# A change to a kernel

A Trainium2 kernel in Tile for eight cores. Each change is traced through the code before it is run; then its result is given, and at the end why.

## The reference

~~~python
import numpy as np
import jax
import jax.numpy as jnp
def _softmax(x, axis=-1):
    return jax.nn.softmax(x, axis=axis)
def _gelu(x):
    return jax.nn.gelu(x, approximate=True)
def _silu(x):
    return jax.nn.silu(x)
def _sigmoid(x):
    return jax.nn.sigmoid(x)
def _layernorm(x, axis=-1, eps=1e-05):
    m = jnp.mean(x, axis=axis, keepdims=True)
    v = jnp.var(x, axis=axis, keepdims=True)
    return (x - m) / jnp.sqrt(v + eps)
def _scatter_add(tgt, idx, src, axis=0):
    return tgt.at[idx].add(src)
def _segment_sum(src, seg, n):
    return jax.ops.segment_sum(src, seg, n)
kernel_name = 'mk_prb_d1_jaxref_r4_ac90a2'
def setup_float32(seed: int=0):
    np.random.seed(seed)
    _w = jnp.asarray
    def _L0_attn_setup():
        import jax, jax.numpy as jnp
        import numpy as np
        EMBED_DIM = 256
        NUM_HEADS = 16
        HEAD_DIM = EMBED_DIM // NUM_HEADS
        B, T = (2, 512)
        key = jax.random.key(0)
        ks = jax.random.split(key, 7)
        s = 0.02
        return {'x': jax.random.normal(ks[0], (B, T, EMBED_DIM), dtype=jnp.float32), 'Wq': jax.random.normal(ks[1], (EMBED_DIM, EMBED_DIM), dtype=jnp.float32) * s, 'bq': jax.random.normal(ks[2], (EMBED_DIM,), dtype=jnp.float32) * s, 'Wkv': jax.random.normal(ks[3], (2 * HEAD_DIM, EMBED_DIM), dtype=jnp.float32) * s, 'bkv': jax.random.normal(ks[4], (2 * HEAD_DIM,), dtype=jnp.float32) * s, 'Wo': jax.random.normal(ks[5], (EMBED_DIM, EMBED_DIM), dtype=jnp.float32) * s, 'bo': jax.random.normal(ks[6], (EMBED_DIM,), dtype=jnp.float32) * s}
    _L0_attn_in = _L0_attn_setup()
    def _L0_ffn_setup():
        import jax, jax.numpy as jnp
        import numpy as np
        from jax import lax
        TOP_K = 1
        key = jax.random.key(0)
        ks = jax.random.split(key, 9)
        B, N, C = (4, 512, 256)
        E, L, R = (6, 100, 16)
        return {'feats': jax.random.normal(ks[0], (B, N, C), jnp.float32), 'A': jax.random.normal(ks[1], (E, L, R), jnp.float32) * 0.05, 'B': jax.random.normal(ks[2], (E, R, C), jnp.float32) * 0.05, 'w_gate': jax.random.normal(ks[3], (C, E), jnp.float32) * 0.02, 'wt_w': jax.random.normal(ks[4], (C, C), jnp.float32) * (1.0 / np.sqrt(C)), 'wt_b': jax.random.normal(ks[5], (C,), jnp.float32) * 0.01, 'wd_w': jax.random.normal(ks[6], (C, C), jnp.float32) * (1.0 / np.sqrt(C)), 'wd_b': jax.random.normal(ks[7], (C,), jnp.float32) * 0.01, 'scale': jnp.full((1,), 0.001, jnp.float32)}
    _L0_ffn_in = _L0_ffn_setup()
    _d = {'L0_attn_x': _L0_attn_in['x'], 'L0_attn_Wq': _L0_attn_in['Wq'], 'L0_attn_bq': _L0_attn_in['bq'], 'L0_attn_Wkv': _L0_attn_in['Wkv'], 'L0_attn_bkv': _L0_attn_in['bkv'], 'L0_attn_Wo': _L0_attn_in['Wo'], 'L0_attn_bo': _L0_attn_in['bo'], 'L0_ffn_A': _L0_ffn_in['A'], 'L0_ffn_B': _L0_ffn_in['B'], 'L0_ffn_w_gate': _L0_ffn_in['w_gate'], 'L0_ffn_wt_w': _L0_ffn_in['wt_w'], 'L0_ffn_wt_b': _L0_ffn_in['wt_b'], 'L0_ffn_wd_w': _L0_ffn_in['wd_w'], 'L0_ffn_wd_b': _L0_ffn_in['wd_b'], 'L0_ffn_scale': _L0_ffn_in['scale']}
    _x0 = _d['L0_attn_x']
    _d['L0_attn_x'] = jax.random.normal(jax.random.fold_in(jax.random.key(0), 1), (16, 512, 256), dtype=_x0.dtype)
    del _x0
    return _d
def reference_float32(L0_attn_x, L0_attn_Wq, L0_attn_bq, L0_attn_Wkv, L0_attn_bkv, L0_attn_Wo, L0_attn_bo, L0_ffn_A, L0_ffn_B, L0_ffn_w_gate, L0_ffn_wt_w, L0_ffn_wt_b, L0_ffn_wd_w, L0_ffn_wd_b, L0_ffn_scale):
    def _L0_attn_ref(x, Wq, bq, Wkv, bkv, Wo, bo):
        import jax, jax.numpy as jnp
        import numpy as np
        EMBED_DIM = 256
        NUM_HEADS = 16
        HEAD_DIM = EMBED_DIM // NUM_HEADS
        B, T = (2, 512)
        bsz, tgt_len, _ = x.shape
        scaling = HEAD_DIM ** (-0.5)
        q = (jnp.einsum('bte,oe->bto', x, Wq) + bq) * scaling
        kv = jnp.einsum('bte,oe->bto', x, Wkv) + bkv
        k, v = (kv[..., :HEAD_DIM], kv[..., HEAD_DIM:])
        qr = q.reshape(bsz, NUM_HEADS * tgt_len, HEAD_DIM)
        attn_weights = jnp.einsum('brd,bsd->brs', qr, k)
        attn_probs = jax.nn.softmax(attn_weights, axis=-1)
        attn_output = jnp.einsum('brs,bsd->brd', attn_probs, v)
        attn_output = attn_output.reshape(bsz, NUM_HEADS, tgt_len, HEAD_DIM)
        attn_output = attn_output.transpose(0, 2, 1, 3).reshape(bsz, tgt_len, EMBED_DIM)
        out = jnp.einsum('bte,oe->bto', attn_output, Wo) + bo
        return out
    def _L0_ffn_ref(feats, A, B, w_gate, wt_w, wt_b, wd_w, wd_b, scale):
        import jax, jax.numpy as jnp
        import numpy as np
        from jax import lax
        TOP_K = 1
        Bsz, N, C = feats.shape
        x = feats.reshape(-1, C)
        n = x.shape[0]
        logits = x @ w_gate
        top_vals, top_idx = lax.top_k(logits, TOP_K)
        top_g = jax.nn.softmax(top_vals, axis=-1)
        gates = jnp.zeros_like(logits).at[jnp.arange(n)[:, None], top_idx].set(top_g)
        tokens = jnp.einsum('elr,erc->elc', A, B)
        attn = jnp.einsum('nc,elc->nel', x, tokens) * C ** (-0.5)
        attn = jax.nn.softmax(attn, axis=-1)
        val = jnp.einsum('elc,dc->eld', tokens, wt_w) + wt_b
        delta_f = jnp.einsum('nel,eld->ned', attn[:, :, 1:], val[:, 1:, :])
        delta = (jnp.einsum('ned,cd->nec', delta_f + x[:, None, :], wd_w) + wd_b) * scale[0]
        combined = jnp.sum(jnp.exp(delta) * gates[:, :, None], axis=1)
        combined = jnp.where(combined == 0, jnp.finfo(jnp.float32).eps, combined)
        out = jnp.log(combined)
        return feats + out.reshape(Bsz, N, C)
    x = L0_attn_x
    xn = _layernorm(x, axis=-1)
    x = x + _L0_attn_ref(xn, L0_attn_Wq, L0_attn_bq, L0_attn_Wkv, L0_attn_bkv, L0_attn_Wo, L0_attn_bo) + _L0_ffn_ref(xn, L0_ffn_A, L0_ffn_B, L0_ffn_w_gate, L0_ffn_wt_w, L0_ffn_wt_b, L0_ffn_wd_w, L0_ffn_wd_b, L0_ffn_scale)
    return x
_drawn_inputs = setup_float32
def setup_float32(seed=0):
    import zlib
    import numpy as np
    out = dict(_drawn_inputs(seed))
    spreads = {}
    factors = {'L0_attn_Wq': 8.0,
     'L0_attn_bq': 8.0,
     'L0_attn_Wkv': 8.0,
     'L0_attn_bkv': 8.0,
     'L0_attn_Wo': 8.0,
     'L0_attn_bo': 5.436,
     'L0_ffn_A': 8.0,
     'L0_ffn_B': 8.0,
     'L0_ffn_w_gate': 8.0,
     'L0_ffn_wt_w': 8.0,
     'L0_ffn_wt_b': 8.0,
     'L0_ffn_wd_w': 8.0,
     'L0_ffn_wd_b': 8.0}
    for name, (base, spread) in spreads.items():
        noise = np.random.default_rng([zlib.crc32(name.encode()), seed]).standard_normal(out[name].shape)
        drawn = base * np.exp(spread * noise) if base else spread * noise
        out[name] = jnp.asarray(drawn.astype(out[name].dtype))
    for name, factor in factors.items():
        out[name] = (out[name] * factor).astype(out[name].dtype)
    return out
def setup_inputs():
    return {k: jnp.asarray(v).astype(jnp.bfloat16) for k, v in setup_float32(0).items()}
def reference(**inputs):
    out = reference_float32(**{k: v.astype(jnp.float32) for k, v in inputs.items()})
    return jax.tree.map(lambda v: v.astype(jnp.bfloat16), out)
~~~

## The kernel

This version passes the check below.

~~~python
from contextlib import ExitStack
from concourse import bass, mybir
from concourse.masks import make_identity
from concourse.kernels.custom_comms.mesh import tile_mesh_allgather_device
from concourse.libnrt import PhysicalAddress, get_dma_mask_from_physical, logical_to_physical_core_id
BF = mybir.dt.bfloat16
F32 = mybir.dt.float32
ALU = mybir.AluOpType
ACTF = mybir.ActivationFunctionType
AX = mybir.AxisListType
SHIFT = 60.0
BIG = float(2**19)
Z_LO, Z_HI = 1e-35, 1e30
LOG_TINY = -103.97208
LOG_EPS = -15.942385
COLS_PER_SLOT = 580.0
def input_shard_spec():
    return {"L0_attn_x": (("core_a", "core_b", "hbm"), None, None)}
def kernel(tc, ins, outs):
    nc = tc.nc
    out = outs[0]
    x = ins["L0_attn_x"]
    with (
        tc.sbuf_pool(name="const", bufs=1) as cp,
        tc.sbuf_pool(name="work", bufs=2) as wp,
        tc.psum_pool(name="psa", bufs=1) as psa,
        tc.psum_pool(name="psb", bufs=1) as psb,
        tc.psum_pool(name="po", bufs=1) as po,
        tc.psum_pool(name="pm", bufs=2) as pm,
        tc.manual_schedule(),
        ExitStack() as stack,
    ):
        every = cp.tile([128, 7, 8, 256], BF, name="every")
        outsb = cp.tile([128, 8, 256], BF, name="outsb")
        xb = [cp.tile([128, 4, 256], BF, name=f"xb{b}") for b in range(2)]
        xv = [x[b].rearrange("(a h t) c -> h a t c", h=4, t=4) for b in range(2)]
        def load(eng, name, shape, src):
            t = cp.tile(shape, BF, name=name)
            eng.dma_start(t[:], src)
            return t
        nc.sync.dma_start(xb[0][:, 0:2], xv[0][:, :, 0:2])
        nc.scalar.dma_start(xb[0][:, 2:4], xv[0][:, :, 2:4])
        kp_ = lambda n: ins[n].rearrange("(k p) e -> p k e", p=128)
        row = lambda ap, n: ap.rearrange("(o c) -> o c", o=1).broadcast_to([n, ap.shape[0]])
        wq = load(nc.sync, "wq", [128, 2, 256], kp_("L0_attn_Wq"))
        wkv = load(nc.scalar, "wkv", [32, 256], ins["L0_attn_Wkv"][:, :])
        nc.scalar.preload_act_table_set("natural_log_exp_and_others")
        braw = cp.tile([32, 4, 16], BF, name="braw")
        nc.sync.dma_start(braw[0:4], ins["L0_attn_bq"].rearrange("(h t d) -> t h d", t=4, d=16))
        nc.sync.dma_start(braw[4:5], ins["L0_attn_bkv"][0:16].rearrange("(o p d) -> p o d", o=1, p=1)
                          .broadcast_to([1, 4, 16]))
        bvb = load(nc.sync, "bvb", [128, 16], row(ins["L0_attn_bkv"][16:32], 128))
        At = load(nc.sync, "At", [100, 6, 16], ins["L0_ffn_A"].rearrange("e l r -> l e r"))
        Bt = load(nc.sync, "Bt", [96, 256], ins["L0_ffn_B"].rearrange("e r c -> (e r) c"))
        wt = load(nc.sync, "wt", [128, 2, 256], kp_("L0_ffn_wt_w"))
        wd = load(nc.sync, "wd", [128, 2, 256], kp_("L0_ffn_wd_w"))
        wo = load(nc.sync, "wo", [128, 2, 256], kp_("L0_attn_Wo"))
        scl = load(nc.sync, "scl", [128, 1], row(ins["L0_ffn_scale"], 128))
        wtb = load(nc.sync, "wtb", [128, 2], ins["L0_ffn_wt_b"].rearrange("(k p) -> p k", p=128))
        wdb = load(nc.sync, "wdb", [1, 256], row(ins["L0_ffn_wd_b"], 1))
        bob = load(nc.sync, "bob", [128, 256], row(ins["L0_attn_bo"], 128))
        nc.sync.dma_start(xb[1][:], xv[1])
        wg = load(nc.sync, "wg", [128, 2, 6], kp_("L0_ffn_w_gate"))
        wz = cp.tile([128, 512], BF, name="wz")
        nc.vector.memset(wz[:], 0.0)
        load_cols = [0.0]
        def free(ap):
            n = 1
            for d in ap.shape[1:]:
                n *= d
            return n
        def mm(o, lhsT, rhs, **kw):
            load_cols[0] += free(rhs) * lhsT.shape[0] / 128 * (0.25 if o.shape[0] == 32 else 1.0)
            nc.tensor.matmul(o, lhsT, rhs, **kw)
        def tr(o, i, idn):
            load_cols[0] += i.shape[0] * i.shape[0] / 128
            nc.tensor.transpose(o, i, idn)
        def keep_warm(o, n):
            for _ in range(n):
                mm(o, wz[:, 0:128], wz[:], start=True, stop=True)
        ident = cp.tile([128, 128], BF, name="ident")
        make_identity(nc, ident[:])
        epsb = cp.tile([128, 1], F32, name="epsb")
        nc.vector.memset(epsb[:], 1e-5)
        wqT = cp.tile([128, 2, 4, 4, 32], BF, name="wqT")
        nc.vector.memset(wqT[:], 0.0)
        wkT = cp.tile([128, 2, 4, 32], BF, name="wkT")
        nc.vector.memset(wkT[:], 0.0)
        bpad = cp.tile([32, 4, 32], BF, name="bpad")
        nc.gpsimd.memset(bpad[:], 0.0)
        nc.gpsimd.memset(bpad[:, :, 16:17], 1.0)
        nc.gpsimd.memset(bpad[0:4, :, 16:17], -4.0 * SHIFT)
        wvT = cp.tile([128, 2, 16], BF, name="wvT")
        vaug = [cp.tile([128, 4, 17], BF, name=f"vaug{b}") for b in range(2)]
        nc.vector.memset(vaug[0][:], 1.0)
        nc.vector.memset(vaug[1][:], 1.0)
        nc.gpsimd.tensor_copy(bpad[0:5, :, 0:16], braw[0:5])
        bmask = cp.tile([96, 6], BF, name="bmask")
        nc.gpsimd.memset(bmask[:], 1.0)
        nc.gpsimd.affine_select(out=bmask[:], in_=bmask[:], compare_op=ALU.is_ge, fill=0.0, base=0,
                                pattern=[[-16, 6]], channel_multiplier=1)
        nc.gpsimd.affine_select(out=bmask[:], in_=bmask[:], compare_op=ALU.is_ge, fill=0.0, base=15,
                                pattern=[[16, 6]], channel_multiplier=-1)
        AI = cp.tile([128, 6, 100], BF, name="AI")
        nc.gpsimd.memset(AI[96:128], 1.0)
        nc.gpsimd.affine_select(out=AI[96:128], in_=AI[96:128], compare_op=ALU.is_equal, fill=0.0, base=0,
                                pattern=[[-1, 6], [0, 100]], channel_multiplier=1)
        nc.gpsimd.affine_select(out=AI[96:128], in_=AI[96:128], compare_op=ALU.not_equal, fill=1.0, base=-6,
                                pattern=[[0, 6], [0, 100]], channel_multiplier=1)
        nzm = cp.tile([120, 5], BF, name="nzm")
        nc.gpsimd.memset(nzm[:], 1.0)
        for e in range(6):
            nc.gpsimd.affine_select(out=nzm[:], in_=nzm[:], compare_op=ALU.not_equal, fill=0.0, base=-100 * e,
                                    pattern=[[120, 5]], channel_multiplier=1)
        GA = cp.tile([120, 5, 104], BF, name="GA")
        nc.gpsimd.memset(GA[:], 1.0)
        BW1 = cp.tile([128, 2, 104], BF, name="BW1")
        nc.gpsimd.memset(BW1[:], 0.0)
        e102 = cp.tile([1, 104], BF, name="e102")
        nc.gpsimd.memset(e102[:], 0.0)
        nc.gpsimd.memset(e102[:, 102:103], 1.0)
        zT = [cp.tile([128, 512], BF, name=f"zT{b}") for b in range(2)]
        ewt = cp.tile([128, 4, 6], F32, name="ewt")
        for e in range(6):
            nc.gpsimd.memset(ewt[:, :, e:e + 1], float(6 - e))
        mbs = cp.tile([128, 4, 8], BF, name="mbs")
        nc.gpsimd.memset(mbs[:], 0.0)
        def mt(shape, dt=F32):
            return pm.tile(shape, dt, name="m", tag="m")
        xn = [cp.tile([128, 4, 256], BF, name=f"xn{b}") for b in range(2)]
        xnT = [cp.tile([128, 2, 4, 128], BF, name=f"xnT{b}") for b in range(2)]
        lnst = [cp.tile([128, 4, 6], F32, name=f"lnst{b}") for b in range(2)]
        lnmv = [cp.tile([128, 4, 2], F32, name=f"lnmv{b}") for b in range(2)]
        lnr = [cp.tile([128, 2, 4], F32, name=f"lnr{b}") for b in range(2)]
        def ln_stats(b, t):
            nc.vector.bn_stats(lnst[b][:, t, :], xb[b][:, t, :])
            nc.vector.bn_aggr(lnmv[b][:, t, :], lnst[b][:, t, :])
        def ln_rstd(b, t0, t1):
            nc.scalar.activation(lnr[b][:, 0, t0:t1], lnmv[b][:, t0:t1, 1], ACTF.Ln, bias=epsb[:])
            nc.scalar.activation(lnr[b][:, 1, t0:t1], lnr[b][:, 0, t0:t1], ACTF.Exp, scale=-0.5)
        def ln_norm(b, t):
            nc.vector.tensor_scalar(xn[b][:, t, :], xb[b][:, t, :], lnmv[b][:, t, 0:1], lnr[b][:, 1, t:t + 1],
                                    ALU.subtract, ALU.mult)
        def ln_T(b, h, copy):
            tp = mt([128, 2, 2, 128], BF)
            for t in range(2):
                for k in range(2):
                    tr(tp[:, k, t, :], xn[b][:, 2 * h + t, k * 128:(k + 1) * 128], ident[:])
            copy(xnT[b][:, :, 2 * h:2 * h + 2, :], tp[:])
        bqT = cp.tile([128, 4], F32, name="bqT")
        bkT = cp.tile([128, 1], F32, name="bkT")
        tqk = {}
        def prep_q_mm():
            tq = tqk[0] = psa.tile([128, 2, 256], BF, name="tq", tag="sa")
            for k in range(2):
                for o in range(2):
                    tr(tq[:, k, o * 128:(o + 1) * 128], wq[:, o, k * 128:(k + 1) * 128], ident[:])
        def prep_q_ev():
            for k in range(2):
                nc.scalar.activation(wqT[:, k, :, :, 0:16],
                                     tqk[0][:, k].rearrange("p (h t d) -> p t h d", t=4, d=16), ACTF.Copy, scale=0.25)
        def prep_kv_mm():
            tk = tqk[1] = psb.tile([128, 2, 32], BF, name="tk", tag="sb")
            for k in range(2):
                tr(tk[:, k, :], wkv[:, k * 128:(k + 1) * 128], ident[0:32, 0:32])
        def prep_kv_ev():
            tk = tqk[1]
            nc.vector.tensor_copy(wkT[:, :, :, 0:16],
                                  tk[:, :, 0:16].rearrange("p k (o d) -> p k o d", o=1).broadcast_to([128, 2, 4, 16]))
            nc.vector.tensor_copy(wvT[:], tk[:, :, 16:32])
        def prep_b():
            tb = psb.tile([128, 32], BF, name="tb", tag="sb")
            tr(tb[:], bpad[:].rearrange("p j d -> p (j d)"), ident[0:32, 0:32])
            nc.vector.tensor_scalar(bqT[:], tb[:, 0:4], 0.25, None, ALU.mult)
            nc.vector.tensor_copy(bkT[:], tb[:, 4:5])
        woT = cp.tile([128, 2, 256], BF, name="woT")
        wdTs = cp.tile([128, 2, 256], BF, name="wdTs")
        wtT = cp.tile([128, 2, 256], BF, name="wtT")
        sclf = cp.tile([128, 1], F32, name="sclf")
        def prep_T(dst, src, scale=None):
            t = mt([128, 2, 256], BF)
            for k in range(2):
                for o in range(2):
                    tr(t[:, k, o * 128:(o + 1) * 128], src[:, o, k * 128:(k + 1) * 128], ident[:])
            if scale is None:
                nc.vector.tensor_copy(dst[:], t[:])
            else:
                nc.vector.tensor_scalar(dst[:], t[:], scale, None, ALU.mult)
        AT = cp.tile([96, 100], BF, name="AT")
        BT = cp.tile([128, 2, 96], BF, name="BT")
        BW = cp.tile([104, 256], BF, name="BW")
        wdbs = cp.tile([1, 256], BF, name="wdbs")
        def prep_A():
            ta = mt([96, 100], BF)
            tr(ta[:], At[:].rearrange("l e r -> l (e r)"), ident[0:100, 0:100])
            nc.vector.tensor_copy(AT[:], ta[:])
            nc.gpsimd.tensor_tensor(AI[0:96], AT[:].rearrange("p (o l) -> p o l", o=1).broadcast_to([96, 6, 100]),
                                    bmask[:].rearrange("p (e o) -> p e o", o=1).broadcast_to([96, 6, 100]), ALU.mult)
        def prep_GA():
            tg = mt([120, 5, 102], BF)
            for i in range(5):
                tr(tg[:, i, :], AI[0:102].rearrange("p e l -> p (e l)")[:, i * 120:(i + 1) * 120],
                                    ident[0:102, 0:102])
            nc.vector.tensor_tensor(GA[:, :, 0:102], tg[:],
                                    nzm[:].rearrange("p (i o) -> p i o", o=1).broadcast_to([120, 5, 102]), ALU.mult)
        def prep_B():
            tb = mt([128, 2, 96], BF)
            for k in range(2):
                tr(tb[:, k, :], Bt[:, k * 128:(k + 1) * 128], ident[0:96, 0:96])
            nc.vector.tensor_copy(BT[:], tb[:])
        def prep_BW1():
            t = mt([128, 2, 96])
            for d in range(2):
                for c in range(2):
                    mm(t[:, d, :], wtT[:, c, d * 128:(d + 1) * 128], BT[:, c, :],
                                     start=c == 0, stop=c == 1)
            nc.vector.tensor_copy(BW1[:, :, 0:96], t[:])
            nc.gpsimd.tensor_copy(BW1[:, :, 96:102],
                                  wtb[:].rearrange("p (k o) -> p k o", o=1).broadcast_to([128, 2, 6]))
            nc.gpsimd.tensor_scalar(wdbs[:], wdb[:], sclf[0:1, :], None, ALU.mult)
        def prep_BW():
            t = mt([104, 256])
            for d in range(2):
                mm(t[:], BW1[:, d, :], wdTs[:, d, :], start=d == 0, stop=False)
            mm(t[:], e102[:], wdbs[:], start=False, stop=True)
            nc.vector.tensor_copy(BW[:], t[:])
        kT = [cp.tile([128, 4, 128], BF, name=f"kT{b}") for b in range(2)]
        def kproj(b, h, act):
            kp = mt([128, 2, 128])
            for k in range(2):
                mm(kp[:].rearrange("p a s -> p (a s)"), wkT[:, k].rearrange("p j d -> p (j d)"),
                                 xnT[b][:, k, 2 * h:2 * h + 2].rearrange("p a s -> p (a s)"), start=k == 0, stop=k == 1)
            if act:
                nc.scalar.activation(kT[b][:, 2 * h:2 * h + 2], kp[:], ACTF.Identity, bias=bkT[:])
            else:
                nc.vector.tensor_scalar(kT[b][:, 2 * h:2 * h + 2], kp[:], bkT[:], None, ALU.add)
        def vproj(b):
            vps = mt([128, 4, 16])
            for c in range(4):
                for k in range(2):
                    mm(vps[:, c, :], xnT[b][:, k, c, :], wvT[:, k, :], start=k == 0, stop=k == 1)
            nc.vector.tensor_tensor(vaug[b][:, :, 0:16], vps[:],
                                    bvb[:].rearrange("p (o d) -> p o d", o=1).broadcast_to([128, 4, 16]), ALU.add)
        qst = {}
        qps = {}
        def qproj(b, tau, split=False):
            qp = qps[b, tau] = mt([128, 512])
            qs = qst[b, tau] = wp.tile([128, 512], BF, name="qs")
            for k in range(2):
                mm(qp[:], wqT[:, k, tau].rearrange("p h d -> p (h d)"),
                   xnT[b][:, k].rearrange("p t (h a) -> p a h t", h=4), start=k == 0, stop=k == 1)
            if split:
                nc.scalar.activation(qs[:, 0:256], qp[:, 0:256], ACTF.Identity, bias=bqT[:, tau:tau + 1])
                nc.vector.tensor_scalar(qs[:, 256:512], qp[:, 256:512], bqT[:, tau:tau + 1], None, ALU.add)
            else:
                nc.vector.tensor_scalar(qs[:], qp[:], bqT[:, tau:tau + 1], None, ALU.add)
        RING = 20
        ring = cp.tile([128, 16, RING, 32], BF, name="ring")
        rzc = cp.tile([128, 136], F32, name="rzc")
        rzall = rzc[:, 0:128].rearrange("p (b t h) -> p b t h", b=2, t=4)
        rzf = rzc[:, 128:136]
        r1 = cp.tile([128, 8, 256], F32, name="r1")
        gb = cp.tile([128, 4, 256], F32, name="gb")
        obs, ons, chs = {}, {}, {}
        budget = [0.0, 0.0]
        qst_started = []
        def scores(unit, wide):
            pool, tag, n = (psa, "sa", 3) if wide else (psb, "sb", 2)
            s = pool.tile([128, n, 512], F32, name=tag, tag=tag)
            budget[0] = max(budget[0] + budget[1] - load_cols[0], -256.0)
            load_cols[0] = 0.0
            if not qst_started:
                qst_started.append(1)
                budget[0] = 512.0
            budget[1] = COLS_PER_SLOT * len(unit)
            while budget[0] >= 256:
                keep_warm(s[:, 0, :], 1)
                budget[0] -= 512
                load_cols[0] -= 512
            for i, (b, tau, c, hq) in enumerate(unit):
                mm(s[:, i, :], kT[b][32 * hq:32 * hq + 32, c, :], qst[b, tau][32 * hq:32 * hq + 32, :],
                   start=True, stop=True)
            m = len(unit)
            b, tau, c, hq = unit[0]
            r = (64 * b + 16 * tau + 4 * c + hq) % RING
            assert r + m <= RING
            nc.scalar.activation(ring[:, :, r:r + m, :].rearrange("p h s a -> p s h a"),
                                 s[:, 0:m].rearrange("p s (h a) -> p s h a", a=32), ACTF.Exp)
        def pv(b, tau, c, h):
            first = c == 0 and h == 0
            if first:
                obs[b, tau] = po.tile([128, 16, 17], F32, name="ob", tag="o")
            r = (64 * b + 16 * tau + 4 * c) % RING
            mm(obs[b, tau][:, h, :], ring[:, h, r:r + 4, :].rearrange("p s a -> p (s a)"), vaug[b][:, c, :],
               start=first, stop=c == 3, skip_group_check=True)
        def norm(b, tau):
            ob = obs[b, tau]
            rz = rzall[:, b, tau, :]
            nc.vector.reciprocal(rz, ob[:, :, 16])
            on = wp.tile([128, 16, 16], BF, name="on")
            nc.vector.tensor_tensor(on[:], ob[:, :, 0:16],
                                    rz.rearrange("p (h o) -> p h o", o=1).broadcast_to([128, 16, 16]), ALU.mult)
            ons[b, tau] = on
        def chainT(b, tau):
            on = ons[b, tau]
            tp = mt([128, 2, 128], BF)
            for k in range(2):
                tr(tp[:, k, :], on[:].rearrange("p h d -> p (h d)")[:, k * 128:(k + 1) * 128], ident[:])
            oT = wp.tile([128, 2, 128], BF, name="oT")
            nc.vector.tensor_copy(oT[:], tp[:])
            chs[b, tau] = oT
        def chainO(b, tau, last=None):
            oT = chs[b, tau]
            ap_ = mt([128, 512])
            for k in range(2):
                mm(ap_[:, 0:256], oT[:, k, :], woT[:, k, :], start=k == 0, stop=k == 1)
            dst = outsb if (b == 1 if last is None else last) else r1
            nc.vector.tensor_tensor(dst[:, b * 4 + tau, :], ap_[:, 0:256], r1[:, b * 4 + tau, :], ALU.add)
        def resid(b, t):
            i8 = b * 4 + t
            nc.gpsimd.tensor_tensor(r1[:, i8, :], xb[b][:, t, :], xn[b][:, t, :], ALU.add)
            nc.gpsimd.tensor_tensor(r1[:, i8, :], r1[:, i8, :], bob[:], ALU.add)
        def fin0(t):
            nc.gpsimd.tensor_tensor(outsb[:, t, :], r1[:, t, :], gb[:, t, :], ALU.add)
        pf = [cp.tile([120, 5, 4, 128], BF, name=f"pf{b}") for b in range(2)]
        GT = [cp.tile([104, 4, 128], BF, name=f"GT{b}") for b in range(2)]
        bc6 = lambda ap: ap.rearrange("p (t o) -> p t o", o=1).broadcast_to([128, 4, 6])
        def ffn_zT(b):
            z = mt([96, 512])
            for k in range(2):
                mm(z[:], BT[:, k, :], xnT[b][:, k].rearrange("p a s -> p (a s)"),
                                 start=k == 0, stop=k == 1)
            nc.vector.tensor_copy(zT[b][0:96, :], z[:])
        def ffn_gate1(b):
            gl = mt([128, 4, 6])
            for t in range(4):
                for k in range(2):
                    mm(gl[:, t, :], xnT[b][:, k, t, :], wg[:, k, :], start=k == 0, stop=k == 1)
            m1 = wp.tile([128, 4], F32, name="m1")
            nc.vector.tensor_reduce(m1[:], gl[:], AX.X, ALU.max)
            eq = wp.tile([128, 4, 6], F32, name="eq")
            nc.vector.tensor_tensor(eq[:], gl[:], bc6(m1[:]), ALU.is_ge)
            nc.vector.tensor_tensor(eq[:], eq[:], ewt[:], ALU.mult)
            m2 = wp.tile([128, 4], F32, name="m2")
            nc.vector.tensor_reduce(m2[:], eq[:], AX.X, ALU.max)
            nc.vector.tensor_tensor(eq[:], eq[:], bc6(m2[:]), ALU.is_equal)
            nc.vector.tensor_scalar(mbs[:, :, 0:6], eq[:], 1.0, BIG, ALU.subtract, ALU.mult)
        def ffn_gate2(b):
            mtp = mt([8, 4, 128], BF)
            for t in range(4):
                tr(mtp[:, t, :], mbs[:, t, :], ident[:])
            nc.vector.tensor_copy(zT[b][96:104, :], mtp[:].rearrange("p t s -> p (t s)"))
        AIf = AI[0:103].rearrange("p e l -> p (e l)")
        def ffn_scores(b, part, rows=102):
            i0, n, pool, tag = ((0, 3, psa, "sa"), (3, 2, psb, "sb"))[part]
            s = pool.tile([128, n, 512], F32, name=tag, tag=tag)
            for ii in range(n):
                i = i0 + ii
                mm(s[0:120, ii, :], AIf[0:rows, i * 120:(i + 1) * 120], zT[b][0:rows, :],
                                 start=True, stop=True)
            nc.scalar.activation(pf[b][:, i0:i0 + n], s[0:120, 0:n, :].rearrange("p i (a s) -> p i a s", a=4),
                                 ACTF.Exp, scale=1.0 / 16.0)
        gns = {}
        def ffn_G(b):
            g = mt([128, 4, 104])
            for t in range(4):
                for i in range(5):
                    mm(g[:, t, :], pf[b][:, i, t, :], GA[:, i, :], start=i == 0, stop=i == 4)
            rz = rzf[:, 4 * b:4 * b + 4]
            nc.vector.reciprocal(rz, g[:, :, 102])
            gn = wp.tile([128, 4, 104], BF, name="gn")
            nc.vector.tensor_tensor(gn[:], g[:], rz.rearrange("p (t o) -> p t o", o=1).broadcast_to([128, 4, 104]),
                                    ALU.mult)
            gns[b] = gn
        def ffn_GT(b):
            gt = mt([104, 4, 128], BF)
            for t in range(4):
                tr(gt[:, t, :], gns[b][:, t, :], ident[:])
            nc.vector.tensor_copy(GT[b][:], gt[:])
        def ffn_out(b, t, add=None):
            i8 = b * 4 + t
            u = mt([128, 256])
            for k in range(2):
                mm(u[:], xnT[b][:, k, t, :], wdTs[:, k, :], start=k == 0, stop=False)
            mm(u[:], GT[b][0:103, t, :], BW[0:103, :], start=False, stop=True)
            a = wp.tile([128, 256], F32, name="a")
            nc.vector.tensor_scalar(a[:], u[:], LOG_TINY, LOG_EPS - LOG_TINY, ALU.is_lt, ALU.mult)
            add = b == 1 if add is None else add
            g = gb[:, t, :] if not add else wp.tile([128, 256], F32, name="g")[:]
            nc.vector.scalar_tensor_tensor(g, u[:], LOG_TINY, a[:], ALU.max, ALU.add)
            if add:
                nc.gpsimd.tensor_tensor(r1[:, i8, :], r1[:, i8, :], g, ALU.add)
        bad = cp.tile([128, 2], BF, name="bad")
        flg = cp.tile([128, 8, 2], BF, name="flg")
        cc = stack.enter_context(tc.collective(replica_groups=[list(range(8))], shared_outs=[every[:], flg[:]], sems=5))
        wu = po.tile([128, 512], F32, name="wu", tag="o")
        keep_warm(wu[:], 7)
        prep_q_mm()
        prep_kv_mm()
        keep_warm(wu[:], 3)
        for t in range(4):
            ln_stats(0, t)
            if t % 2:
                ln_rstd(0, t - 1, t + 1)
        prep_q_ev()
        for h in range(2):
            ln_norm(0, 2 * h)
            ln_norm(0, 2 * h + 1)
            if h == 0:
                prep_kv_ev()
            ln_T(0, h, nc.scalar.copy if h == 0 else nc.vector.tensor_copy)
        prep_b()
        kproj(0, 0, True)
        qproj(0, 0, True)
        chunks = ((0, 4), (4, 6), (6, 7), (7, 8))
        def send(i):
            t0, t1 = chunks[i]
            last = i == len(chunks) - 1
            engs = [mybir.EngineType.Pool, mybir.EngineType.SP] + [mybir.EngineType.Activation] * last
            for arm in tc.SwitchCoreId(engs):
                rank = arm.logical % 8
                root = logical_to_physical_core_id(arm.logical % 128 - rank, arm.node_id_4, trn_type="TRN2")
                if rank:
                    pa = PhysicalAddress.from_phys(root, node_id=arm.node_id_4)
                    cc.remote_dma(every[:, rank - 1, t0:t1, :].rearrange("p t c -> p (t c)"),
                                  outsb[:, t0:t1, :].rearrange("p t c -> p (t c)"),
                                  remote_sem=cc.sems[i], pid=pa.pnc, routing_id=pa.rid,
                                  dma_engine_mask=get_dma_mask_from_physical(int(arm) % 128, root))
                else:
                    if i == 0:
                        cc.wait_entry_barrier(synchronizes=[every[:]])
                    inc = 0
                    for r in range(1, 8):
                        src = logical_to_physical_core_id(arm.logical % 128 + r, arm.node_id_4, trn_type="TRN2")
                        inc += bin(get_dma_mask_from_physical(src, root)).count("1")
                    cc.wait_inc(cc.sems[i], inc, acquire=[every[:, :, t0:t1, :]])
                    b, s0, s1 = t0 // 4, t0 % 4, t0 % 4 + t1 - t0
                    ov = out.rearrange("(r b) (a h t) c -> b h a r t c", b=2, h=4, t=4)[b]
                    nc.sync.dma_start(ov[:, :, 0, s0:s1], outsb[:, t0:t1, :])
                    for h in range(4):
                        eng = nc.scalar if last and h % 2 else nc.sync
                        eng.dma_start(ov[h, :, 1:8, s0:s1], every[32 * h:32 * h + 32, :, t0:t1, :])
        H = {}
        def at(b, u, *fns):
            H.setdefault((b, u), []).extend(fns)
        def wd_prep():
            nc.vector.tensor_copy(sclf[:], scl[:])
            prep_T(wdTs, wd, sclf[:])
        L = lambda f, *a: (lambda: f(*a))
        cp_v = nc.vector.tensor_copy
        def q_at(b, u, tau, bb=None):
            at(b, u, L(qproj, b if bb is None else bb, tau))
        P = [(0, 0), (0, 1), (0, 2), (0, 3), (1, 0), (1, 1), (1, 2), (1, 3)]
        for u, p in zip((3, 9, 16, 23, 29, 35, 41), P[1:]):
            at(0, u, L(qproj, *p))
        at(0, 0, L(kproj, 0, 1, False), L(vproj, 0), L(resid, 0, 0))
        at(0, 1, prep_A)
        at(0, 2, prep_B, L(resid, 0, 1))
        at(0, 4, prep_GA, L(ln_stats, 1, 0))
        at(0, 5, L(prep_T, wtT, wt), L(resid, 0, 2))
        at(0, 6, L(prep_T, woT, wo), L(ln_stats, 1, 1))
        at(0, 7, wd_prep)
        at(0, 8, L(ln_stats, 1, 2), L(resid, 0, 3))
        at(0, 10, prep_BW1, L(ln_stats, 1, 3))
        at(0, 11, L(ffn_gate1, 0))
        at(0, 13, prep_BW, L(ln_rstd, 1, 0, 4))
        at(0, 14, L(ffn_zT, 0))
        at(0, 15, L(ffn_gate2, 0))
        at(0, 17, L(ln_norm, 1, 0), L(ln_norm, 1, 1))
        at(0, 18, L(ln_norm, 1, 2), L(ln_norm, 1, 3))
        at(0, 19, L(ln_T, 1, 0, cp_v))
        at(0, 20, L(ln_T, 1, 1, cp_v))
        at(0, 21, L(kproj, 1, 0, False), L(resid, 1, 0), L(resid, 1, 1))
        at(0, 22, L(kproj, 1, 1, False), L(resid, 1, 2), L(resid, 1, 3))
        at(0, 24, L(vproj, 1))
        at(0, 25, L(ffn_scores, 0, 0), L(ffn_scores, 0, 1))
        at(0, 26, L(ffn_gate1, 1))
        at(0, 27, L(ffn_G, 0))
        at(0, 28, L(ffn_zT, 1))
        at(0, 30, L(ffn_GT, 0))
        at(0, 31, L(ffn_gate2, 1))
        at(0, 32, L(ffn_out, 0, 0))
        at(0, 33, L(ffn_out, 0, 1))
        at(0, 34, L(ffn_out, 0, 2))
        at(0, 36, L(ffn_out, 0, 3))
        at(0, 37, *[L(fin0, t) for t in range(4)], L(ffn_scores, 1, 0), L(ffn_scores, 1, 1))
        at(0, 39, L(ffn_G, 1))
        at(0, 40, L(ffn_GT, 1))
        at(0, 39, L(send, 0))
        at(0, 43, L(ffn_out, 1, 0))
        at(0, 44, L(ffn_out, 1, 1))
        at(0, 45, L(ffn_out, 1, 2))
        at(0, 46, L(ffn_out, 1, 3))
        at(0, 46, L(send, 1))
        LAG = 2
        pending = []
        later = []
        gu = 0
        slots = [(b, tau, c, hq) for b in range(2) for tau in range(4) for c in range(4) for hq in range(4)]
        while slots:
            n = (3, 2)[gu % 2]
            unit, slots = slots[:n], slots[n:]
            scores(unit, gu % 2 == 0)
            held = None
            quota = 4 * n + 4
            while pending and pending[0][0] <= gu - LAG and quota:
                it = pending[0][1]
                if held and it[:2] != held:
                    break
                pv(*pending.pop(0)[1])
                quota -= 1
                if it[2] == 3 and it[3] == 15:
                    held = it[:2]
                    norm(*held)
                    later.append([1, L(chainT, *held)])
                    later.append([3, L(chainO, *held)])
            for it in later:
                if it[0] == 0:
                    it[1]()
                it[0] -= 1
            later = [it for it in later if it[0] >= 0]
            for f in H.get((0, gu), []):
                f()
            pending += [(gu, (bb, tau, c, h)) for bb, tau, c, hq in unit if hq == 3 for h in range(16)]
            gu += 1
        while pending:
            pv(*pending.pop(0)[1])
        norm(1, 3)
        chainT(1, 3)
        okt = wp.tile([128, 136], F32, name="okt")
        nc.vector.tensor_scalar(okt[:], rzc[:], Z_LO, None, ALU.is_ge)
        nc.vector.scalar_tensor_tensor(okt[:], rzc[:], Z_HI, okt[:], ALU.is_le, ALU.mult)
        okm = wp.tile([128, 1], F32, name="okm")
        nc.vector.tensor_reduce(okm[:], okt[:], AX.X, ALU.min)
        nc.vector.tensor_scalar(bad[:], okm[:].broadcast_to([128, 2]), -1.0, 1.0, ALU.mult, ALU.add)
        chainO(1, 3)
        cc.remote_dma_broadcast_einops(flg[:], bad[:], remote_sem=cc.sems[4], repeat="R p f -> S p R f")
        cc.wait_inc(cc.sems[4], 16, acquire=[flg[:]])
        send(2)
        send(3)
        anyb = cp.tile([128, 1], BF, name="anyb")
        nc.vector.tensor_reduce(anyb[:], flg[:].rearrange("p r f -> p (r f)"), AX.X, ALU.max)
        one1 = cp.tile([128, 1], BF, name="one1")
        nc.vector.memset(one1[:], 1.0)
        fsum = mt([1, 1])
        mm(fsum[:], anyb[:], one1[:], start=True, stop=True)
        fint = cp.tile([1, 1], mybir.dt.int32, name="fint")
        nc.vector.tensor_copy(fint[:], fsum[:])
        stack.close()
        flag = nc.values_load(fint[:], min_val=0, max_val=128)
        with tc.If(flag > 0):
            identf = cp.tile([128, 128], F32, name="identf")
            nc.vector.tensor_copy(identf[:], ident[:])
            mpad = cp.tile([128, 4, 4, 32], F32, name="mpad")
            nc.vector.memset(mpad[:], 0.0)
            for b in range(2):
                nc.vector.memset(mbs[:], 0.0)
                ffn_gate1(b)
                ffn_gate2(b)
                for t in range(4):
                    st_ = psb.tile([128, 2, 512], F32, name="sb", tag="sb")
                    for h in range(2):
                        mm(st_[:, h, 0:300], zT[b][0:102, 128 * t:128 * t + 128], AIf[0:102, 300 * h:300 * h + 300],
                           start=True, stop=True)
                    mx = wp.tile([128, 1], F32, name="mx")
                    nc.vector.tensor_reduce(mx[:], st_[:, :, 0:300], AX.XY, ALU.max)
                    nc.vector.tensor_scalar(mbs[:, t, 6:7], mx[:], -1.0, None, ALU.mult)
                ffn_gate2(b)
                ffn_scores(b, 0, 103)
                ffn_scores(b, 1, 103)
                ffn_G(b)
                ffn_GT(b)
                for t in range(4):
                    resid(b, t)
                    ffn_out(b, t, True)
                for tau in range(4):
                    qproj(b, tau)
                    qs = qst[b, tau]
                    for nb in range(4):
                        for hq in range(4):
                            pool, tag, n = ((psa, "sa", 3), (psb, "sb", 2))[hq % 2]
                            sm = pool.tile([128, n, 512], F32, name=tag, tag=tag)
                            mm(sm[:, 0, :], qs[32 * hq:32 * hq + 32, 128 * nb:128 * nb + 128],
                               kT[b][32 * hq:32 * hq + 32].rearrange("p c s -> p (c s)"), start=True, stop=True)
                            mx = wp.tile([128, 1], F32, name="mx")
                            nc.vector.tensor_reduce(mx[:], sm[:, 0, :], AX.X, ALU.max)
                            nc.vector.tensor_scalar(mpad[:, nb, hq, 16:17], mx[:], -1.0, None, ALU.mult)
                    tm = mt([128, 4, 128])
                    for nb in range(4):
                        tr(tm[:, nb, :], mpad[:, nb].rearrange("p h d -> p (h d)"), identf[:])
                    tms = wp.tile([128, 512], F32, name="tms")
                    nc.vector.tensor_copy(tms[:], tm[:].rearrange("p n s -> p (n s)"))
                    nc.vector.scalar_tensor_tensor(qs[:], qps[b, tau][:], bqT[:, tau:tau + 1], tms[:], ALU.add, ALU.add)
                    for c in range(4):
                        for hp in range(2):
                            s2 = psb.tile([128, 2, 512], F32, name="sb", tag="sb")
                            for i in range(2):
                                hq = 2 * hp + i
                                mm(s2[:, i, :], kT[b][32 * hq:32 * hq + 32, c, :], qs[32 * hq:32 * hq + 32, :],
                                   start=True, stop=True)
                            r = (64 * b + 16 * tau + 4 * c + 2 * hp) % RING
                            nc.scalar.activation(ring[:, :, r:r + 2, :].rearrange("p h s a -> p s h a"),
                                                 s2[:].rearrange("p s (h a) -> p s h a", a=32), ACTF.Exp)
                        for h in range(16):
                            pv(b, tau, c, h)
                    norm(b, tau)
                    chainT(b, tau)
                    chainO(b, tau, True)
            ev2 = cp.tile([128, 8, 2048], BF, name="ev2")
            tile_mesh_allgather_device(tc, ev2[:], outsb[:].rearrange("p a c -> p (a c)"), "R P F -> S P R F",
                                       replica_groups=[list(range(8))])
            for r in range(8):
                for b in range(2):
                    nc.sync.dma_start(out[2 * r + b].rearrange("(a h t) c -> h a t c", h=4, t=4),
                                      ev2[:, r, 1024 * b:1024 * b + 1024].rearrange("p (t c) -> p t c", t=4))
~~~

## The check

Each version is built for the chip and then run in the instruction-level simulator with its race detector on. The run must end, and the outputs must be finite and agree with the reference within bounds. A version can fail by a data race, a semaphore race, a deadlock, NaN or inf, wrong values, a read of memory that it has not written, or a refusal by the build. The simulator fills memory that was never written with NaN and refuses most reads of bytes that still belong to an earlier tile. Tile gives a tile its slot at its first write; tiles of one tag take their slots in the order in which the code first writes them, while other ready work may be reordered; a deadlock over slots is found when the kernel is built. The race detector takes semaphore waits and drains, with what follows from them, as order. Queue order serves between TensorE's matmuls and transposes, except in the row-tile case below; on another engine it does not order a compute instruction's write after an earlier compute instruction's read, whatever the distance. It also counts as data races, when nothing orders them, two engines on one PSUM bank and 32-partition quadrant, reads included; two matmuls from different row tiles of one tiling mode into one bank and quadrant; and two Pool instructions in which different Q7 cores both read or both write the same 16 partitions, the cores being counted from each operand's start partition. A wait on an engine's compute instruction covers its earlier compute instructions. Most reads of SBUF or PSUM bytes last written under another tensor's name are refused, padding included.

## Change 1, to the kernel above

~~~diff
--- before.py
+++ after.py
@@ -13,7 +13,7 @@
 Z_LO, Z_HI = 1e-35, 1e30
 LOG_TINY = -103.97208
 LOG_EPS = -15.942385
-COLS_PER_SLOT = 580.0
+COLS_PER_SLOT = 520.0
 def input_shard_spec():
     return {"L0_attn_x": (("core_a", "core_b", "hbm"), None, None)}
 def kernel(tc, ins, outs):
@@ -260,7 +260,8 @@
         rzall = rzc[:, 0:128].rearrange("p (b t h) -> p b t h", b=2, t=4)
         rzf = rzc[:, 128:136]
         r1 = cp.tile([128, 8, 256], F32, name="r1")
-        gb = cp.tile([128, 4, 256], F32, name="gb")
+        gb = cp.tile([128, 6, 256], F32, name="gb")
+        FUSED = ((1, 2), (1, 3))
         obs, ons, chs = {}, {}, {}
         budget = [0.0, 0.0]
         qst_started = []
@@ -314,14 +315,14 @@
             ap_ = mt([128, 512])
             for k in range(2):
                 mm(ap_[:, 0:256], oT[:, k, :], woT[:, k, :], start=k == 0, stop=k == 1)
-            dst = outsb if (b == 1 if last is None else last) else r1
+            dst = outsb if ((b, tau) in FUSED if last is None else last) else r1
             nc.vector.tensor_tensor(dst[:, b * 4 + tau, :], ap_[:, 0:256], r1[:, b * 4 + tau, :], ALU.add)
         def resid(b, t):
             i8 = b * 4 + t
             nc.gpsimd.tensor_tensor(r1[:, i8, :], xb[b][:, t, :], xn[b][:, t, :], ALU.add)
             nc.gpsimd.tensor_tensor(r1[:, i8, :], r1[:, i8, :], bob[:], ALU.add)
-        def fin0(t):
-            nc.gpsimd.tensor_tensor(outsb[:, t, :], r1[:, t, :], gb[:, t, :], ALU.add)
+        def fin(i8):
+            nc.gpsimd.tensor_tensor(outsb[:, i8, :], r1[:, i8, :], gb[:, i8, :], ALU.add)
         pf = [cp.tile([120, 5, 4, 128], BF, name=f"pf{b}") for b in range(2)]
         GT = [cp.tile([104, 4, 128], BF, name=f"GT{b}") for b in range(2)]
         bc6 = lambda ap: ap.rearrange("p (t o) -> p t o", o=1).broadcast_to([128, 4, 6])
@@ -360,12 +361,17 @@
                                  start=True, stop=True)
             nc.scalar.activation(pf[b][:, i0:i0 + n], s[0:120, 0:n, :].rearrange("p i (a s) -> p i a s", a=4),
                                  ACTF.Exp, scale=1.0 / 16.0)
-        gns = {}
-        def ffn_G(b):
-            g = mt([128, 4, 104])
-            for t in range(4):
+            budget[1] += COLS_PER_SLOT * n
+        gns, gts = {}, {}
+        def ffn_G(b, half=None):
+            if half != 1:
+                gts[b] = mt([128, 4, 104])
+            g = gts[b]
+            for t in range(4) if half is None else (2 * half, 2 * half + 1):
                 for i in range(5):
                     mm(g[:, t, :], pf[b][:, i, t, :], GA[:, i, :], start=i == 0, stop=i == 4)
+            if half == 0:
+                return
             rz = rzf[:, 4 * b:4 * b + 4]
             nc.vector.reciprocal(rz, g[:, :, 102])
             gn = wp.tile([128, 4, 104], BF, name="gn")
@@ -385,8 +391,8 @@
             mm(u[:], GT[b][0:103, t, :], BW[0:103, :], start=False, stop=True)
             a = wp.tile([128, 256], F32, name="a")
             nc.vector.tensor_scalar(a[:], u[:], LOG_TINY, LOG_EPS - LOG_TINY, ALU.is_lt, ALU.mult)
-            add = b == 1 if add is None else add
-            g = gb[:, t, :] if not add else wp.tile([128, 256], F32, name="g")[:]
+            add = (b, t) in FUSED if add is None else add
+            g = gb[:, i8, :] if not add else wp.tile([128, 256], F32, name="g")[:]
             nc.vector.scalar_tensor_tensor(g, u[:], LOG_TINY, a[:], ALU.max, ALU.add)
             if add:
                 nc.gpsimd.tensor_tensor(r1[:, i8, :], r1[:, i8, :], g, ALU.add)
@@ -451,47 +457,43 @@
         def q_at(b, u, tau, bb=None):
             at(b, u, L(qproj, b if bb is None else bb, tau))
         P = [(0, 0), (0, 1), (0, 2), (0, 3), (1, 0), (1, 1), (1, 2), (1, 3)]
-        for u, p in zip((3, 9, 16, 23, 29, 35, 41), P[1:]):
+        for u, p in zip((3, 10, 16, 23, 30, 36, 42), P[1:]):
             at(0, u, L(qproj, *p))
         at(0, 0, L(kproj, 0, 1, False), L(vproj, 0), L(resid, 0, 0))
-        at(0, 1, prep_A)
-        at(0, 2, prep_B, L(resid, 0, 1))
-        at(0, 4, prep_GA, L(ln_stats, 1, 0))
-        at(0, 5, L(prep_T, wtT, wt), L(resid, 0, 2))
-        at(0, 6, L(prep_T, woT, wo), L(ln_stats, 1, 1))
-        at(0, 7, wd_prep)
-        at(0, 8, L(ln_stats, 1, 2), L(resid, 0, 3))
-        at(0, 10, prep_BW1, L(ln_stats, 1, 3))
-        at(0, 11, L(ffn_gate1, 0))
-        at(0, 13, prep_BW, L(ln_rstd, 1, 0, 4))
-        at(0, 14, L(ffn_zT, 0))
-        at(0, 15, L(ffn_gate2, 0))
-        at(0, 17, L(ln_norm, 1, 0), L(ln_norm, 1, 1))
-        at(0, 18, L(ln_norm, 1, 2), L(ln_norm, 1, 3))
-        at(0, 19, L(ln_T, 1, 0, cp_v))
-        at(0, 20, L(ln_T, 1, 1, cp_v))
-        at(0, 21, L(kproj, 1, 0, False), L(resid, 1, 0), L(resid, 1, 1))
-        at(0, 22, L(kproj, 1, 1, False), L(resid, 1, 2), L(resid, 1, 3))
-        at(0, 24, L(vproj, 1))
-        at(0, 25, L(ffn_scores, 0, 0), L(ffn_scores, 0, 1))
-        at(0, 26, L(ffn_gate1, 1))
-        at(0, 27, L(ffn_G, 0))
-        at(0, 28, L(ffn_zT, 1))
-        at(0, 30, L(ffn_GT, 0))
-        at(0, 31, L(ffn_gate2, 1))
-        at(0, 32, L(ffn_out, 0, 0))
-        at(0, 33, L(ffn_out, 0, 1))
-        at(0, 34, L(ffn_out, 0, 2))
-        at(0, 36, L(ffn_out, 0, 3))
-        at(0, 37, *[L(fin0, t) for t in range(4)], L(ffn_scores, 1, 0), L(ffn_scores, 1, 1))
-        at(0, 39, L(ffn_G, 1))
+        at(0, 1, prep_A, prep_B, L(resid, 0, 1))
+        at(0, 2, L(prep_T, wtT, wt), L(resid, 0, 2))
+        at(0, 4, L(prep_T, woT, wo), L(ln_stats, 1, 0))
+        at(0, 5, wd_prep, L(ln_stats, 1, 1), L(resid, 0, 3))
+        at(0, 6, prep_BW1, L(ln_stats, 1, 2))
+        at(0, 7, prep_BW, L(ln_stats, 1, 3))
+        at(0, 8, L(ln_rstd, 1, 0, 4))
+        at(0, 9, L(ln_norm, 1, 0), L(ln_norm, 1, 1))
+        at(0, 11, L(ln_norm, 1, 2), L(ln_norm, 1, 3))
+        at(0, 12, L(ffn_zT, 0))
+        at(0, 13, L(ffn_gate1, 0), L(ln_T, 1, 0, cp_v))
+        at(0, 15, L(ffn_gate2, 0), *[L(resid, 1, t) for t in range(4)])
+        at(0, 17, L(ln_T, 1, 1, cp_v))
+        at(0, 18, prep_GA)
+        at(0, 19, L(ffn_scores, 0, 0), L(kproj, 1, 0, False), L(ffn_scores, 0, 1))
+        at(0, 20, L(kproj, 1, 1, False), L(vproj, 1))
+        at(0, 24, L(ffn_zT, 1))
+        at(0, 25, L(ffn_G, 0, 0))
+        at(0, 26, L(ffn_G, 0, 1))
+        at(0, 27, L(ffn_GT, 0), L(ffn_gate1, 1))
+        at(0, 29, L(ffn_gate2, 1))
+        at(0, 31, L(ffn_out, 0, 0))
+        at(0, 32, L(ffn_out, 0, 1), L(fin, 0))
+        at(0, 33, L(ffn_scores, 1, 0), L(ffn_out, 0, 2), L(ffn_scores, 1, 1), L(fin, 1))
+        at(0, 37, L(ffn_out, 0, 3), L(fin, 2), L(fin, 3))
+        at(0, 38, L(ffn_G, 1, 0))
+        at(0, 39, L(ffn_G, 1, 1), L(send, 0))
         at(0, 40, L(ffn_GT, 1))
-        at(0, 39, L(send, 0))
-        at(0, 43, L(ffn_out, 1, 0))
-        at(0, 44, L(ffn_out, 1, 1))
-        at(0, 45, L(ffn_out, 1, 2))
-        at(0, 46, L(ffn_out, 1, 3))
+        at(0, 41, L(ffn_out, 1, 0), L(fin, 4))
+        at(0, 43, L(ffn_out, 1, 1), L(fin, 5))
+        at(0, 44, L(ffn_out, 1, 2))
+        at(0, 45, L(ffn_out, 1, 3))
         at(0, 46, L(send, 1))
+        at(0, 50, L(send, 2))
         LAG = 2
         pending = []
         later = []
@@ -502,7 +504,7 @@
             unit, slots = slots[:n], slots[n:]
             scores(unit, gu % 2 == 0)
             held = None
-            quota = 4 * n + 4
+            quota = 4 * n + 2
             while pending and pending[0][0] <= gu - LAG and quota:
                 it = pending[0][1]
                 if held and it[:2] != held:
@@ -527,17 +529,16 @@
             pv(*pending.pop(0)[1])
         norm(1, 3)
         chainT(1, 3)
+        chainO(1, 3)
+        send(3)
         okt = wp.tile([128, 136], F32, name="okt")
         nc.vector.tensor_scalar(okt[:], rzc[:], Z_LO, None, ALU.is_ge)
         nc.vector.scalar_tensor_tensor(okt[:], rzc[:], Z_HI, okt[:], ALU.is_le, ALU.mult)
         okm = wp.tile([128, 1], F32, name="okm")
         nc.vector.tensor_reduce(okm[:], okt[:], AX.X, ALU.min)
         nc.vector.tensor_scalar(bad[:], okm[:].broadcast_to([128, 2]), -1.0, 1.0, ALU.mult, ALU.add)
-        chainO(1, 3)
         cc.remote_dma_broadcast_einops(flg[:], bad[:], remote_sem=cc.sems[4], repeat="R p f -> S p R f")
         cc.wait_inc(cc.sems[4], 16, acquire=[flg[:]])
-        send(2)
-        send(3)
         anyb = cp.tile([128, 1], BF, name="anyb")
         nc.vector.tensor_reduce(anyb[:], flg[:].rearrange("p r f -> p (r f)"), AX.X, ALU.max)
         one1 = cp.tile([128, 1], BF, name="one1")
~~~

### Trace

1. Hunks in order.
- `COLS_PER_SLOT` 580 to 520: the number of filler matmuls in `scores`.
- `gb` grows from 4 to 6 blocks (+2 KiB per partition); `FUSED` names (1,2) and (1,3).
- `chainO`: where `last` is not given, its destination is `outsb` only for FUSED pairs, otherwise `r1`. `fin0(t)` becomes `fin(i8)`, which adds `r1` and `gb` into `outsb` on Pool.
- `ffn_scores` adds to `budget[1]`. `ffn_G` may run in halves, holding one tag "m" bank in `gts`.
- `ffn_out`: non-FUSED blocks write `gb[:, i8]`; FUSED blocks add into `r1`.
- The hook table is rewritten; `send(2)` moves to unit 50.
- `quota` goes from `4 * n + 4` to `4 * n + 2`.
- Tail: `chainO(1, 3)` and `send(3)` move ahead of the flag work.

2. Fillers. `while budget[0] >= 256` takes off 512 each trip, so it ends. The fillers write `s[:, 0, :]` before the real `start=True` matmul into the same bank, on the same engine. Only their number changes, so no value depends on it.

3. `gb` index. Non-FUSED i8 runs over 0..5, within six blocks. In the recovery branch `add` is True and `gb` is unused. The 2 KiB growth is small.

4. Units. `slots` has 128 entries taken 3, 2, 3, 2, so 25 pairs use 125 and unit 50 takes the last three. Units are 0..50, and the hook at 50 does run.

5. Preparation order. `prep_B` at 1 and `wtT` at 2 precede `prep_BW1` at 6; `wd_prep` at 5 writes `sclf` and `wdTs` before 6 and 7. `prep_A` at 1 precedes `prep_GA` at 18 and `ffn_scores` at 19. `zT[0]` rows 0:96 come at 12 and rows 96:104 at 15, ahead of the read of 102 rows at 19. For b=1 these are 24, 29 and 33. `mbs` is read by `ffn_gate2(0)` at 15 before `ffn_gate1(1)` rewrites it at 27. Each producer is ahead of its reader.

6. Layer norm of b=1. Statistics come at 4 to 7, `ln_rstd` at 8, `ln_norm` at 9 and 11, `ln_T` at 13 and 17, `kproj` at 19 and 20, `vproj` at 20. The first b=1 score is slot 64 (5·12+4), unit 25; `resid(1, t)` at 15 follows `xn` at 11. Nothing is read early.

7. `qproj` at 3, 10, 16, 23, 30, 36, 42. First uses are slots 16, 32, 48, 64, 80, 96, 112, in units 6, 12, 19, 25, 32, 38, 44, all later. The two `qs` slots: (1,2) at 36 reuses that of (1,0), last read by slot 79 in unit 31; (1,3) at 42 reuses that of (1,1), last read by slot 95 in unit 38. These close.

8. Split `ffn_G`. The tile is taken at unit 25 and released after 26, and again at 38 and 39. Tag "m" has two buffers. At 25 nothing else is hooked, and the second half allocates none. The `start=i == 0` matmul of the second half clears bits over the bank, but the first half's groups are finished and no later matmul adds to their columns; the Trainium skill's PSUM page says `first_mm` clears bits, not data. No loss and no slot cycle.

9. Now `fin`. It must be traced after both `ffn_out` and `chainO` of its block, since `chainO` now leaves its sum in `r1`. When does each `chainO` run? `later` gets `[1, chainT]` and `[3, chainO]` in the unit of `norm`, and that unit decrements both at once. So `chainT` runs one unit later and `chainO` three units later, before that unit's hooks.

10. `pv` count. Group g ends at slot 4g+3 and may be popped two units after. Quotas are 14 on even units and 10 on odd units. First trips:
- unit 3: 10 of 16; unit 4: 24; unit 5: 32; unit 6: 46; unit 7: 48; unit 8: 62.
- unit 9: reaches 64 and stops at the tau boundary. `norm(0,0)` is at 9, `chainO` at 12.

11. Continuing:
- 128 at unit 15, `chainO(0,1)` at 18.
- 192 at unit 21, `chainO(0,2)` at 24.
- unit 27 stands at 250, so 256 comes at unit 28 and `chainO(0,3)` at 31.
- 288 at 31, 302 at 32, 312 at 33, 320 at 34: `chainO(1,0)` at 37.

`fin(0..3)` at 32, 33, 37, 37 follow, with `ffn_out(0, ·)` at 31, 32, 33, 37 ahead of each. `fin(4)` at 41 follows 37 and the same hook's `ffn_out(1, 0)`. All five blocks are complete when summed.

12. Block 5, pair (1,1). Its last group is g=23, slot 95 = 5·19, unit 38, poppable from unit 40. Before unit 40 at most 23·16 = 368 items were available. Counts: 330 at unit 35, 344 at 36, 352 at 37, 366 at 38, 368 at 39. Unit 40 has n=3 and quota 14, giving 382. The target is 6·64 = 384, two short. Unit 41 pops the last two, so `norm(1,1)` is at 41, `chainT` at 42 and `chainO(1,1)` at 44.

13. `at(0, 43, L(ffn_out, 1, 1), L(fin, 5))` therefore runs one unit before `chainO(1,1)`. Could something still add the attention term? (1,1) is not in FUSED, so `chainO` at 44 writes `r1[:, 5, :]`, and no later call writes `outsb[:, 5, :]`. Tile keeps the program order: `fin(5)` reads the old `r1`, and `chainO` overwrites it afterwards. The old quota of 16 would have reached 384 at unit 40 and placed `chainO` at 43 ahead of the hook; the new quota removes that.

14. What lands: `outsb[:, 5, :]` holds x + xn + bo + ffn, without attn·Wo. `send(1)` at 46 ships blocks 4 and 5, so every core's t=1 rows of its second batch lack the projected attention. The bytes are written and ordered, hence finite. Size: `Wkv` and `Wo` are scaled to 0.16 and xn has unit variance over 256 channels, so v is about 2.5 and the missing term is of order one or more. It cannot hide in rounding.

15. Does the recovery branch repair it? It would recompute everything, but `flag` depends only on `rzc`, the reciprocals of the sums, which stay normal. It is not expected to be taken.

16. Remaining places. Unit 42: 398, 43: 408, 44: 422, 45: 432, 46: 446, 47: 448. `chainO(1,2)` falls at 50, in `later` before the hook `send(2)`. `ffn_out(1, 2)` and `ffn_out(1, 3)` at 44 and 45 precede their `chainO`.

Ring: slot 4g+20 must be written after group g is consumed. g=23 is consumed at 41 and slot 112 comes at 44; g=15 at 28 against slot 80 at 32. It holds. The tail move puts `chainO(1, 3)` after `chainT(1, 3)` and before `send(3)`, with semaphores indexed per chunk as before.

17. Weighing: one fault, certain on every schedule because it is fixed by trace order. No build refusal, slot cycle, unordered access or unwritten read appears before it. The forecast is a run that ends with finite outputs, missing the attention term for the second batch's t=1 tokens.

Verdict before the run: it gives wrong values (chance of passing: 4 in 100).

### Result

The version gave wrong values.

~~~text
AssertionError: relative error 3.243933e-01 > 2e-2
assert 0.3243932878416775 < 0.02
~~~

## Trying a fix

Step 13 found this fault: the relative error 3.243933e-01 against 2e-2 is the missing projected attention in block 5, summed by `fin(5)` at unit 43 before `chainO(1, 1)` at 44. Moving `fin(5)` to unit 44 keeps the new quota and still precedes `send(1)` at 46.

~~~diff
--- before.py
+++ after.py
@@ -490,6 +490,6 @@
         at(0, 40, L(ffn_GT, 1))
         at(0, 41, L(ffn_out, 1, 0), L(fin, 4))
-        at(0, 43, L(ffn_out, 1, 1), L(fin, 5))
-        at(0, 44, L(ffn_out, 1, 2))
+        at(0, 43, L(ffn_out, 1, 1))
+        at(0, 44, L(fin, 5), L(ffn_out, 1, 2))
         at(0, 45, L(ffn_out, 1, 3))
         at(0, 46, L(send, 1))
~~~

Matured `later` entries run before the hooks of a unit, so `chainO(1, 1)` writes `r1[:, 5, :]` at 44 before `fin(5)` reads it. `gb[:, 5, :]` is complete from 43, and `send(1)` stays behind at 46. The recount puts the other four `fin` sums and `send(2)` after their `chainO`. No tile or semaphore is added; a second value fault hidden under the first remains a small risk. Chance of passing: 94 in 100.

The patched version passed the check.

The pass confirms that `fin(5)` at unit 44 gives every core values within the bound; the patched version was not run on a chip. The patch cures the fault with one moved call and gives up only the summing one unit earlier. The forecast's "the other four `fin` sums" is wrong: five remain, `fin(0)` to `fin(4)`. Instead, `fin(5)` could be queued in `later` behind `chainO(1, 1)`.

## Why change 1 failed

The rule comes from the code: a final sum must be traced after its producers, since Tile orders accesses as traced and cannot know the intended sum. A chip would compute the same wrong block (not run).

In the first kernel, `fin0` served only b = 0. For b = 1, `chainO` itself wrote `outsb`, so the attention term could not miss the sum. The FFN term could: by the old quota `chainO(1, 0)` runs at 37 and `chainO(1, 1)` at 43, while `ffn_out(1, 0)` at 43 and `ffn_out(1, 1)` at 44 add into `r1` only after it was read. The first kernel passed without that term in blocks 4 and 5, so a pass does not show that every term is in the sum. The `gb` path and `fin` of change 1, with `fin(5)` at 44, bring it in.

The trace in hindsight. Steps 12 and 13 decided it, and they hold: the recount from unit 3 to unit 47 gives the trace's totals throughout, and the other five `fin` calls follow their producers. Step 13's "no later call writes" leaves out `chainO(b, tau, True)` in the recovery branch, which step 15 takes up.

Step 14's "of order one or more" is an estimate, and step 15's claim that the sums "stay normal" was not computed. The failing run settles that the loss exceeds the bound. It also settles that the recovery branch did not repair the output, since that branch rebuilds `r1` through `resid` and writes `outsb` afresh. The trace named no second fault, and the patched version, which differs only in the unit of `fin(5)`, showed none.

To carry over. When a final sum, or the call that makes one of its terms, stands at a fixed unit while the unit of the other follows from a quota, recount the pops to each tile's last item with the new quota and compare the two units, including the order of `later` and hooks within one unit.
